# A change to a kernel

A Trainium2 kernel in raw Bass. Each change is traced through the code before it is run; then its result is given, and at the end why.

## The inputs

From the reference program:

~~~python
kernel_name = 'mk_seq_postln_d2_jaxref_r8_f0d519'
~~~

The reference program's inputs, by name, type and shape:

~~~text
L0_attn_x: float32 [4, 1024, 128]
L0_attn_in_proj_w: float32 [772, 128]
L0_attn_conv_w: float32 [512, 4]
L0_attn_conv_b: float32 [512]
L0_attn_dt_bias: float32 [4]
L0_attn_A_log: float32 [4]
L0_attn_D: float32 [4]
L0_attn_norm_w: float32 [256]
L0_attn_out_proj_w: float32 [128, 256]
L0_attn_gate_w: float32 [512, 128]
L0_attn_up_w: float32 [512, 128]
L0_attn_down_w: float32 [128, 512]
L0_attn_mixer_scale: float32 [128]
L0_attn_mlp_scale: float32 [128]
L0_ffn_W: float32 [8, 128, 128]
L0_ffn_b: float32 [8, 128]
L0_ffn_Wg: float32 [8, 128]
L0_ffn_bg: float32 [8]
L1_attn_ln_g: float32 [128]
L1_attn_ln_b: float32 [128]
L1_attn_w_qkv: float32 [128, 384]
L1_attn_b_qkv: float32 [384]
L1_attn_w_rel: float32 [8, 16]
L1_attn_w_out: float32 [128, 128]
L1_attn_b_out: float32 [128]
L1_ffn_w_gate: float32 [128, 8]
L1_ffn_c_fc: float32 [8, 128, 384]
L1_ffn_c_proj: float32 [8, 192, 128]
~~~

## The kernel

This version passes the check below. Parts that the changes do not touch are left out, as marked.

~~~python
from contextlib import ExitStack
import numpy as np
import concourse.bass as bass
from concourse import mybir
F32 = mybir.dt.float32
BF16 = mybir.dt.bfloat16
I32 = mybir.dt.int32
U32 = mybir.dt.uint32
ALU = mybir.AluOpType
ACT = mybir.ActivationFunctionType
AX = mybir.AxisListType
P = 128
# ... lines 13 to 15 left out
NT = L // P
HALF = L // 2
HT = NT // 2
D_INNER = 256
NSTATE = 128
SSM_HEADS = 4
SSM_DIM = D_INNER // SSM_HEADS
TAPS = 4
CONV_TILES = (D_INNER + 2 * NSTATE) // P
# ... lines 25 to 29 left out
HD = D // HEADS
QUAD = 4
# ... lines 32 to 37 left out
OWN_ROWS = len(PARTS) * HD
# ... lines 39 to 41 left out
VSTEP = HD + 1
# ... lines 43 to 57 left out
PROJECTED = [(0, n) for n in range(6)] + [(1, n) for n in range(6)]
CONVOLVED = [i for i, (H, n) in enumerate(PROJECTED) if n < CONV_TILES]
N_PROJ = len(PROJECTED)
N_CONV = len(CONVOLVED)
# ... lines 62 to 74 left out
TURN_NO = {kind_b: i for i, kind_b in enumerate(TURNS)}
# ... lines 76 to 85 left out
def build(nc, t):
    with ExitStack() as ctx:
        def sb(name, shape, dt=F32):
            return ctx.enter_context(nc.sbuf_tensor(name, shape, dt))
# ... lines 90 to 99 left out
        ident = sb("ident", [P, P])
        ident16 = sb("ident16", [P, P], BF16)
        ones = sb("ones", [P, P])
        ones16 = sb("ones16", [P, P], BF16)
        upto = sb("upto", [P, P])
        after = sb("after", [P, P])
# ... lines 106 to 109 left out
        w_in = sb("w_in", [P, 2 * D_INNER + 2 * NSTATE + SSM_HEADS])
        conv_w = sb("conv_w", [P, CONV_TILES, TAPS])
        conv_b = sb("conv_b", [P, CONV_TILES])
        dt_bias = sb("dt_bias", [P, SSM_HEADS])
        a_neg = sb("a_neg", [P, SSM_HEADS])
# ... lines 115 to 130 left out
        w_qkv = sb("w_qkv", [P, 3 * D])
        b_q = sb("b_q", [P, 1])
        b_k = sb("b_k", [P, 1])
        b_v = sb("b_v", [P, D])
        w_proj = sb("w_proj", [P, D])
        b_proj = sb("b_proj", [P, D])
        rel_own = sb("rel_own", [P, 1])
        rel_other = sb("rel_other", [P, 1])
        M_COLS, T_COLS = 16396, 14136
        space = sb("space", [P, M_COLS + T_COLS])
        M, T = space[:, 0:M_COLS], space[:, M_COLS:M_COLS + T_COLS]
        raw = M[:, 0:4108].rearrange("p (f n) -> p f n", f=CONV_TILES)
# ... lines 143 to 152 stand in the diff
        AQ = M[0:SCORE_ROWS + SHIFT_PARTS, 0:8192].bitcast(BF16).rearrange("p (h n) -> p h n", h=HEADS)
        BK = M[0:SCORE_ROWS + SHIFT_PARTS, 8192:16384].bitcast(BF16).rearrange("p (h n) -> p h n", h=HEADS)
        hidT = T[:, 0:4096].rearrange("p (f n) -> p f n", f=HID_TILES)
        junk = T[:, 0:1024].rearrange("p (t d) -> p t d", t=NT)
        x1n = T[:, 2048:3072].rearrange("p (t d) -> p t d", t=NT)
        silu_g = T[:, 4096:5120].rearrange("p (s n) -> p s n", s=2)
        g3T = T[0:3 * E, 5120:5632].bitcast(BF16)
        gT = T[0:E, 5632:6656]
        xs = T[:, 6656:8704].rearrange("p (s n) -> p s n", s=XS_SLOTS)
        qrest = T[:, 1024:2048]
        qf = T[:, 6656:7680]
        kf = T[:, 7680:8704]
# ... lines 165 to 194 left out
        rstd_mix = sb("rstd_mix", [P, NT])
        ss = sb("ss", [P, NT])
        rstd3 = sb("rstd3", [P, NT])
        o_rec = sb("o_rec", [P, HT, QUAD])
        smax = sb("smax", [P, 2, 16])
        shift16 = sb("shift16", [P, SHIFT_PARTS, 16], BF16)
        shiftT = sb("shiftT", [SHIFT_PARTS * 16, P], BF16)
        dtz = sb("dtz", [P, NT, SSM_HEADS])
        dtu = sb("dtu", [P, NT, SSM_HEADS])
        dts = sb("dts", [P, NT, SSM_HEADS])
        dts2 = sb("dts2", [P, NT, SSM_HEADS])
# ... lines 206 to 212 stand in the diff
        hst = sb("hst", [P, 2, SSM_HEADS, SSM_DIM])
        hdec = sb("hdec", [P, SSM_HEADS, SSM_DIM])
        lg = sb("lg", [P, NT, E])
        sc = sb("sc", [P, NT, E])
        red = sb("red", [P, NT])
        top8 = sb("top8", [P, NT, 8])
        idx8 = sb("idx8", [P, NT, 8], U32)
        idxf = sb("idxf", [P, NT, 8])
        pick = sb("pick", [P, TOPK, NT, E])
        pw = sb("pw", [P, TOPK, NT, E])
        gsel = sb("gsel", [P, NT, E])
# ... lines 224 to 239 left out
        def carve(cols):
            place[0] += cols
            assert place[0] <= M_COLS
            return M[:, place[0] - cols:place[0]]
# ... lines 244 to 251 left out
        res = carve(B * NT * TOPK * D).rearrange("p (b t d) -> p b t d", b=B, t=NT)
        fin = carve(B * NT * D).rearrange("p (b t d) -> p b t d", b=B, t=NT)
        fin_mv = carve(4 * NT).rearrange("p (s t k) -> p s t k", s=2, t=NT)
        fin_var = carve(2 * NT).rearrange("p (s t) -> p s t", s=2)
        fin_rstd = carve(2 * NT).rearrange("p (s t) -> p s t", s=2)
        fin_shift = carve(2 * NT).rearrange("p (s t) -> p s t", s=2)
        ex_ids = sb("ex_ids", [P, 2, CAP_TILES], U32)
        ps = ctx.enter_context(nc.psum_tensor("ps", [P, 8, HALF], F32))
        def sem(name):
            return ctx.enter_context(nc.semaphore(name))
        S = type("Stages", (), {n: sem(n) for n in """
# ... lines 263 to 270 stand in the diff
            qk_psum v_psum q_ready k_ready q_part k_part q_rest k_rest v_ready rows_stored v_stored dve_step
            pos_back rows_back0 rows_back1 rows_back2 rows_back3 v_back0 v_back1
            s_psum s_max shift_hi shift_cut shiftT_psum shiftT_sb shift_stored shift_back
            st_psum p_ready pv_done pv_evac pvT_psum o_recip o_ready tbank_free
            oT_psum oT_sb proj_out res_bias x3_kept pick16_ready rank_psum slot_ready row_ids scattered rows_out
            """.split()})
        x_loaded = [sem(f"x_loaded{s}") for s in range(2)]
        v_back = S.v_back0, S.v_back1
        rows_back = S.rows_back0, S.rows_back1, S.rows_back2, S.rows_back3
        ex_loaded = [sem(f"ex_loaded{s}") for s in range(EX_SLOTS)]
        ex_tr, ex_xT_ready, ex_up, ex_silu_ready, ex_hid_ready, ex_down, ex_out_ready, ex_ids_ready, all_scattered = (
# ... lines 282 to 301 left out
        def bank(i):
            return ps[:, i, :]
        def tiles4(i):
            return ps[:, i, :].rearrange("p (t d) -> p t d", t=HT)
        def per_tile(ap):
            return ap.unsqueeze(2).to_broadcast([P, ap.shape[1], D])
# ... lines 308 to 314 left out
        TRB, STUB, SEGB, YB, OUTB = 0, 1, 2, 3, 4
        SB, STB, PVB, TB = 0, 4, 6, 7
        MIX_BANK = OUTB, YB
        def proj_bank(i):
            return OUTB if i % 2 == 0 else YB
# ... lines 320 to 333 left out
        ] + [(d_col[SSM_DIM * (h % 2):SSM_DIM * (h % 2 + 1), h // 2:h // 2 + 1], row(t["D"][h:h + 1], SSM_DIM))
             for h in range(SSM_HEADS)] + [
# ... lines 336 to 347 left out
        LAST_MAMBA = max(s for s, (m, p, q) in enumerate(SLOTS) if m is not None)
        @block.sync
        def _(sp):
# ... lines 351 to 365 left out
            sp.dma_start(expert_in.rearrange("(p c) d -> p c d", p=P),
                         blank[:].unsqueeze(1).to_broadcast([P, E * CAPACITY // P, ROW])).then_inc(S.zero_filled, 16)
# ... lines 368 to 370 left out
            def store_rows(b):
                for s in range(3):
                    sp.wait_ge(S.q_part, 3 * b + s + 1)
                    for n, (qp, kp) in enumerate(PARTS):
# ... lines 375 to 378 left out
                    for n, (qp, kp) in enumerate(PARTS):
# ... lines 380 to 389 left out
            def position_rows():
                sp.wait_ge(S.pos_stored, 2 * 16)
                for n, (qp, kp) in enumerate(PARTS):
                    lo = OWN_ROWS + HD * n
                    sp.dma_start(AQ[lo:lo + HD, :, :], pos_q_parts[qp].unsqueeze(1)
                                 .to_broadcast([HD, HEADS, L])).then_inc(S.pos_back, 16)
                    sp.dma_start(BK[lo:lo + HD, :, :], pos_k_parts[kp]).then_inc(S.pos_back, 16)
                sp.dma_start(BK[SCORE_ROWS:SCORE_ROWS + SHIFT_PARTS].rearrange("p h (r n) -> p (h r) n", n=P),
                             ones16[0:SHIFT_PARTS].unsqueeze(1).to_broadcast([SHIFT_PARTS, HEADS * NT, P])).then_inc(S.pos_back, 16)
            def values_of(b):
                sp.dma_start(v_now[:, b % 2].rearrange("p t n -> p (t n)"), v_rows[b]).then_inc(v_back[b % 2], 16)
            for s, (m, p, q) in enumerate(SLOTS):
# ... lines 402 to 404 left out
                if s == LAST_MAMBA + 1:
                    sp.wait_ge(S.x1_ready, 2 * B)
# ... lines 407 to 461 left out
        def _(pe):
            def transposes(src, dst, done, n=HT):
                for i in range(n):
                    last = nc.tensor.transpose(tile(dst, i), src(i), ident[:])
                last.then_inc(done, 1)
            def tile(a, n):
                return a[:, n * P:(n + 1) * P]
            def mm(out, lhsT, rhs, first=True, last=True):
                return nc.tensor.matmul(out, lhsT, rhs, start=first, stop=last)
            def turned(kind, b):
                return 2 * TURN_NO[kind, b]
            def input_turned(b):
                pe.wait_ge(S.in_norm, 2 * b + 2)
                if b >= 1:
# ... lines 476 to 482 stand in the diff
                pe.wait_ge(S.in_T, 2 * b + 2)
                for i in range(NT):
                    last = mm(bank(TRB)[:, SSM_HEADS * i:SSM_HEADS * i + SSM_HEADS], tile(xinT, i),
                              w_in[:, 768:768 + SSM_HEADS])
                last.then_inc(S.dt_psum, 1)
# ... lines 488 to 494 stand in the diff
                H, n = PROJECTED[i]
                pe.wait_ge(S.in_T, 2 * b + H + 1)
                if i >= 2:
                    pe.wait_ge(S.proj_used, N_PROJ * b + i - 1)
                elif b >= 1:
                    pe.wait_ge(S.x1_ready, 2 * b - 1 + i)
                mm(bank(proj_bank(i)), tile(w_in, (n + 2) % 6), xinT[:, half(H)]).then_inc(S.proj_psum, 1)
            def chunk_front(b, c):
                if c == 0:
                    pe.wait_ge(S.xbc_ready, N_CONV * b + CONV_TILES)
                    pe.wait_ge(S.decay_exp, b + 1)
                if c == HT:
                    pe.wait_ge(S.xbc_ready, N_CONV * b + N_CONV)
                if c >= 1:
                    pe.wait_ge(S.xdt_ready, NT * b + c)
                    pe.wait_ge(S.gm_ready, NT * b + c)
                    pe.wait_ge(S.btok_ready, NT * b + c)
                for i, f in enumerate((0, 1, 2)):
                    nc.tensor.transpose(tile(bank(TRB), i), tile(xbc[:, f], c), ident[:])
                mm(tile(bank(TRB), 3), tile(xbc[:, 2], c), tile(xbc[:, 3], c)).then_inc(S.tr_psum, 1)
# ... lines 515 to 533 stand in the diff
                elif c % 2 == 0:
# ... lines 535 to 547 stand in the diff
                pe.wait_ge(S.sq_ready, HT * b + 2 * H + 2)
# ... lines 549 to 554 stand in the diff
                for i in range(HT):
                    n = H * HT + i
                    for j in range(2):
                        mm(tile(bank(MIX_BANK[H]), i), tile(zg[:, j], n), w_out[:, j], j == 0, j == 1)
                    for j in range(2):
                        last = mm(bank(STUB)[:, n:n + 1], tile(y1[:, j], n), ones[:, 0:1], j == 0, j == 1)
                last.then_inc(S.mix_psum, 1)
            def rows_turned_tail(b):
                for H in range(2):
                    pe.wait_ge(S.normed, 6 * b + 4 + H + 1)
                    if b + 1 < B:
                        pe.wait_ge(*((S.hid_ready, 2 * HID_TILES * (b + 2)), (S.skip_sum, 2 * (b + 2)))[H])
# ... lines 567 to 569 left out
            def qkv(b):
                for i in range(2):
                    for H in range(2):
# ... lines 573 to 578 left out
                        mm(bank(((5, 7), (6, 5))[i][H]), tile(w_qkv, i), xnT[:, half(H)]).then_inc(S.qk_psum, 1)
                for H in range(2):
                    pe.wait_ge(*((S.q_ready, 2 * b + 2), (S.k_ready, 2 * b + 1))[H])
                    for i in range(HT):
                        last = mm(tile(bank((7, 6)[H]), i), tile(xnT, H * HT + i), w_qkv[:, 2 * D:3 * D])
# ... lines 584 to 590 left out
            def hidden(b, n):
# ... lines 592 to 598 left out
                mm(bank(mlp_bank(2 * n)), tile(w_gate, f), xnT[:, half(H)]).then_inc(S.mlp_psum, 1)
                if n >= 1:
                    pe.wait_ge(S.gate_silu, 2 * HID_TILES * b + n)
                mm(bank(mlp_bank(2 * n + 1)), tile(w_up, f), xnT[:, half(H)]).then_inc(S.mlp_psum, 1)
            def down(b, H):
                pe.wait_ge(S.late_ready, N_LATE)
                pe.wait_ge(S.hid_ready, 2 * HID_TILES * b + 2 * HID_TILES - 1 + H)
                for i in range(HT):
                    for f in range(HID_TILES):
                        last = mm(tile(bank(5 + H), i), tile(hidT[:, f], H * HT + i), w_down[:, f], f == 0, f == HID_TILES - 1)
                last.then_inc(S.down_psum, 1)
            def rows_turned_moe(b):
                pe.wait_ge(S.hid_ready, 2 * HID_TILES * (b + 1))
                for H, to in enumerate((7, 5)):
# ... lines 613 to 616 left out
            def route(to, w):
                for i in range(NT):
                    last = mm(bank(to)[:, E * i:E * i + E], tile(xnT, i), w[:])
# ... lines 620 to 626 left out
            def gates_turned(b):
                pe.wait_ge(S.gsel_ready, b + 1)
                for n in range(NT):
                    last = nc.tensor.transpose(bank((7, 5)[n // HT])[0:E, (n % HT) * P:(n % HT + 1) * P], gsel[:, n, :], ident[:])
# ... lines 631 to 636 left out
            def gate_rows(b, k):
# ... lines 638 to 641 left out
                elif k == 1:
# ... lines 643 to 645 left out
                mm(bank(6 + k % 2), pick_rows[:, e, :], g3T[:, half(H)]).then_inc(S.gate_rows, 1)
            def expert_sum(b, k):
                H, e = k // E, k % E
                if e == 0:
# ... lines 650 to 653 left out
                    for i in range(HT):
                        mm(tile(bank(5), i), gT[:, (H * HT + i) * P:(H * HT + i + 1) * P], b_exp[:], i == 0, False)
# ... lines 656 to 658 left out
                for i in range(HT):
                    last = mm(tile(bank(5), i), tile(xs[:, k % XS_SLOTS], i), w_exp[:, e, :], False,
# ... lines 661 to 665 left out
            for m, p, q in SLOTS:
# ... lines 667 to 672 left out
                    rows_turned_mlp(p)
                for n in range(2 * HID_TILES):
                    if p is not None:
                        hidden(p, n)
                    if m is not None:
                        project(m, 4 + n)
                if p is not None:
                    down(p, 0)
                    down(p, 1)
                if m is not None:
                    decay_sums(m)
                    chunk_front(m, 0)
# ... lines 685 to 698 stand in the diff
                            mix_out(m, 0)
                    if p is not None and c == HT:
# ... lines 701 to 708 stand in the diff
                        if c == 1:
                            route0(p)
                        if c == HT:
                            gate_rows(p, 0)
                            gate_rows(p, 1)
                        for k in SUMS_AT.get(c, ()):
                            expert_sum(p, k)
                if m is not None:
                    mix_out(m, 1)
                if p is not None:
                    for k in SUMS_LAST:
                        expert_sum(p, k)
                if m is not None and m + 1 < B:
                    input_turned(m + 1)
            def score_matmul(pair, kh):
# ... lines 724 to 731 left out
                mm(bank(b0 + kh), AQ[0:SCORE_ROWS, head, q0:q0 + P], BK[0:SCORE_ROWS, head, half(kh)]).then_inc(S.s_psum, 1)
# ... lines 733 to 743 left out
            def weight_matmul(unit):
# ... lines 745 to 750 left out
                mm(bank(STB + unit % 2), BK[:, head, kt * P:(kt + 1) * P], AQ[:, head, half(N % 2)]).then_inc(S.st_psum, 1)
            def pv_burst(step):
# ... lines 753 to 759 left out
                for g in range(QUAD):
                    lo = VSTEP * (QUAD * (n // 2) + g)
                    last = mm(bank(PVB)[32 * g:32 * g + 32, :], v_now[:, b % 2, kt, lo:lo + 32],
# ... lines 763 to 771 left out
            def heads_projected(b, H, to):
                pe.wait_ge(S.oT_sb, 2 * b + H + 1)
                for i in range(HT):
                    last = mm(tile(bank(to), i), tile(xnT, H * HT + i), w_proj[:])
# ... lines 776 to 782 left out
            def rank_sums(b, to):
                pe.wait_ge(S.pick16_ready, b + 1)
                m = pick16[:].rearrange("p t e -> p (t e)")
                mm(bank(to)[:, 0:NT * E], before16[:], m)
                mm(bank(to)[:, NT * E:2 * NT * E], ones16[:], m).then_inc(S.rank_psum, 1)
# ... lines 788 to 812 left out
            pe.wait_ge(S.x1_ready, 2 * B)
# ... lines 814 to 857 left out
            def rows_turned(e):
# ... lines 859 to 861 left out
                for i in range(CAP_TILES):
                    last = nc.tensor.transpose(tile(bank(7 * (e % 2)), i), ex_in[:, e % EX_SLOTS, i, 0:D], ident[:])
                last.then_inc(ex_tr, 1)
            def up(e, j):
# ... lines 866 to 869 left out
                for k in range(2):
                    last = mm(bank(1 + 2 * j + k)[0:FFH], cfc[:, e % EX_SLOTS, k * D_GATE + j * FFH:k * D_GATE + (j + 1) * FFH],
                              ex_xT[:, e % 2])
                last.then_inc(ex_up, 1)
            def down1(e):
# ... lines 875 to 878 left out
                for i in range(CAP_TILES):
                    for j in range(2):
                        last = mm(tile(bank(5 + s), i), ex_hid[0:FFH, s, j, i * P:(i + 1) * P], cproj[:, e % EX_SLOTS, j],
# ... lines 882 to 894 left out
        def _(act):
# ... lines 896 to 900 left out
            def xnT_free(kind, b):
# ... lines 902 to 907 left out
                elif kind == "mlp":
                    act.wait_ge(S.mlp_psum, 4 * HID_TILES * (b + 1))
                elif kind == "moe":
# ... lines 911 to 922 left out
                if b >= 1:
                    act.wait_ge(S.in_T_psum, 2 * b)
                    act.wait_ge(S.in_norm, 2 * b)
                squares(xin[:, b % 2], ss_in, S.ss1, xin_n)
            def mixed_squares(b, H):
                act.wait_ge(S.x1_ready, 2 * b + H + 1)
                if b == 0:
                    act.wait_ge(S.parts_cut, 6)
                else:
                    act.wait_ge(S.down_psum, 2 * b)
                    act.wait_ge(S.rstd3_ok, 2 * b - 1 + H)
# ... lines 934 to 941 stand in the diff
            def step_exp(b):
                act.wait_ge(S.dt_abs, b + 1)
                nc.scalar.activation(dtu[:], dts[:], ACT.Exp, scale=-1.0).then_inc(S.dt_u, 1)
            def decays(b):
# ... lines 946 to 952 stand in the diff
                lo = H * HALF
                if i == 0 and b >= 1:
                    act.wait_ge(S.mix_psum, 2 * b)
                    act.wait_ge(S.conv_done, N_CONV * b)
                act.wait_ge(S.proj_psum, N_PROJ * b + i + 1)
                if n < CONV_TILES:
                    nc.scalar.activation(raw[:, n, TAPS - 1 + lo:TAPS - 1 + lo + HALF], bank(proj_bank(i)), ACT.Copy)\
                        .then_inc(S.proj_used, 1)
                else:
                    nc.scalar.activation(zg[:, n - CONV_TILES, half(H)], bank(proj_bank(i)), ACT.Silu).then_inc(S.proj_used, 1)
            def tap(b, j):
                H, f = PROJECTED[CONVOLVED[j]]
                if j == 0:
# ... lines 966 to 972 stand in the diff
                                     scale=conv_w[:, f, 0:1], bias=conv_b[:, f:f + 1]).then_inc(S.tap0, 1)
            def silu_conv(b, j):
                H, f = PROJECTED[CONVOLVED[j]]
                act.wait_ge(S.conv_done, N_CONV * b + j + 1)
                nc.scalar.activation(xbc[:, f, half(H)], xbc[:, f, half(H)], ACT.Silu).then_inc(S.xbc_ready, 1)
            def evac_queries(b):
                for H in range(2):
                    act.wait_ge(S.qk_psum, 4 * b + H + 1)
                    nc.scalar.activation(qf[:, half(H)], bank((5, 7)[H]), ACT.Identity,
                                         scale=float(HD) ** -0.5, bias=b_q[:]).then_inc(S.q_ready, 1)
            def cut_part(b, s):
# ... lines 984 to 996 left out
            def route_exp(nth):
                act.wait_ge(S.route_shift, 2 * nth + 2)
                nc.scalar.activation(sc[:], lg[:], ACT.Exp).then_inc(S.route_exp, 1)
            def evac_gates(b):
                act.wait_ge(S.gT_psum, b + 1)
                for H in range(2):
                    last = nc.scalar.activation(gT[:, half(H)], bank((7, 5)[H])[0:E], ACT.Copy)
                last.then_inc(S.gT_sb, 1)
            def chunk_copy(b, c):
                act.wait_ge(S.tr_psum, NT * b + c + 1)
                act.wait_ge(S.gm_ready, NT * b + c + 1)
                if c >= 2:
                    act.wait_ge(S.stu_psum, (NT - 1) * b + c - 1)
# ... lines 1010 to 1020 stand in the diff
                nc.scalar.activation(y1[:, :, own2], zg[:, :, own2], ACT.Square, scale=float(D_INNER) ** -0.5).then_inc(S.sq_ready, 1)
            input_squares(0)
            act.wait_ge(S.w_early, EARLY_LOADED)
            nc.scalar.activation(a_neg[:], a_neg[:], ACT.Exp).then_inc(S.a_exp, 1)
            act.wait_ge(S.prepared, 1)
            for m, p, q in SLOTS:
                if m is not None:
                    evac_input(m)
                    step_exp(m)
                if p is not None:
                    mixed_squares(p, 1)
# ... lines 1032 to 1040 left out
                    if m is not None:
                        evac_projection(m, 4 + n)
                        if 4 + n in CONVOLVED:
                            tap(m, CONVOLVED.index(4 + n))
                        if n >= 1:
                            silu_conv(m, n - 1)
                if m is not None:
                    silu_conv(m, N_CONV - 1)
                    decays(m)
                    chunk_copy(m, 0)
                if q is not None:
                    act.wait_ge(S.w_late, LATE_LOADED)
# ... lines 1053 to 1060 stand in the diff
                    act.wait_ge(S.w_late, LATE_LOADED)
                    nc.scalar.activation(pick_rows[:].rearrange("k e n -> k (e n)"), pick_in, ACT.Copy).then_inc(S.late_ready, 1)
# ... lines 1063 to 1073 stand in the diff
                        evac_T("moe", p, (7, 5))
                    if p is not None and c == 2:
                        route_exp(p)
                    if q is not None and c < 3:
                        cut_part(q, c)
                    if m is not None and m + 1 < B and c == HT + 1:
                        input_squares(m + 1)
                if m is not None:
                    gated_squares(m, HT - 1)
                    mixed_squares(m, 0)
            def evac_pv(N):
                act.wait_ge(S.pv_done, NT * (N + 1))
# ... lines 1086 to 1121 left out
            for unit in range(32 * HALVES * B):
# ... lines 1123 to 1128 left out
                nc.scalar.activation(prob[:, QUAD * (step % PROB_SETS) + unit % QUAD, :], bank(STB + unit % 2), ACT.Exp)\
# ... lines 1130 to 1175 left out
        def _(pool):
# ... lines 1177 to 1181 left out
            const(g.memset(ident[:], 0.0))
            const(g.memset(upto[:], 1.0))
            const(g.memset(after[:], 1.0))
            const(g.memset(before16[:], 1.0))
            const(g.memset(ident16[:], 0.0))
            const(g.memset(ones[:], 1.0))
# ... lines 1188 to 1193 left out
            const(g.affine_select(out=ident[:], in_=ident[:], compare_op=ALU.not_equal, fill=1.0, **sel))
            const(g.affine_select(out=ident16[:], in_=ident16[:], compare_op=ALU.not_equal, fill=1.0, **sel))
            const(g.affine_select(out=after[:], in_=after[:], compare_op=ALU.is_gt, fill=0.0, **sel))
            flip = dict(channel_multiplier=-1, pattern=[[1, P]], base=0)
            const(g.affine_select(out=upto[:], in_=upto[:], compare_op=ALU.is_ge, fill=0.0, **flip))
# ... lines 1199 to 1217 left out
                    pool.wait_ge(S.in_norm, 2 * b)
                inverse_root(ss_in[:], RMS_EPS, rstd_in[:], S.ss1, NT * b + NT, S.rstd_in_ok, b + 1)
            def mix_root(b, H):
                if b >= 1:
                    pool.wait_ge(S.x1_ready, 2 * b - 1 + H)
                inverse_root(mix_sq[:, own(H)], 1e-5, rstd_mix[:, own(H)], S.mix_var, 2 * b + H + 1, S.mix_rstd, 2 * b + H + 1)
            def mlp_root(b, H):
                if b >= 1:
                    pool.wait_ge(S.xn3, 2 * b - 1 + H)
                inverse_root(ss[:, own(H)], RMS_EPS, rstd3[:, own(H)], S.ss3, NT * b + HT * (H + 1), S.rstd3_ok, 2 * b + H + 1)
            def norm_root(kind, nth, H):
# ... lines 1229 to 1237 stand in the diff
                                av[:, c].unsqueeze(2).to_broadcast([P, SSM_HEADS, P]), ALU.mult).then_inc(S.aU_ready, 1)
            def chunk_decays(b, c):
                pool.wait_ge(S.decay_exp, b + 1)
                pool.wait_ge(S.xdt_ready, NT * b + c + 1)
                if c >= 2:
                    pool.wait_ge(S.stu_psum, (NT - 1) * b + c - 1)
                g.tensor_tensor(xw[:, c % 2], xdt[:, c % 2],
                                decay[:, 0, c].unsqueeze(2).to_broadcast([P, SSM_HEADS, SSM_DIM]),
                                ALU.mult).then_inc(S.xw_ready, 1)
                pool.wait_ge(S.h_ready, NT * b + c + 1)
                g.tensor_tensor(hdec[:], hst[:, c % 2],
                                decay[:, 1, c].unsqueeze(2).to_broadcast([P, SSM_HEADS, SSM_DIM]),
                                ALU.mult).then_inc(S.hdec_ready, 1)
            def skip_rows(b):
                pool.wait_ge(S.x1_ready, 2 * b + 2)
# ... lines 1253 to 1257 left out
            for m, p, q in SLOTS:
                if p is not None:
                    mlp_root(p, 1)
                if m is not None:
                    decays_so_far(m, 0)
                    decays_so_far(m, 1)
                    if m >= 1:
                        pool.wait_ge(S.y_psum, NT * m)
                    g.memset(hst[:, 0], 0.0).then_inc(S.h_ready, 1)
# ... lines 1267 to 1291 left out
            def bias_rows(b):
                pool.wait_ge(S.normed, 6 * b + 6)
                g.tensor_tensor(kept(b), kept(b), b_proj[:].unsqueeze(1).to_broadcast([P, NT, D]), ALU.add).then_inc(S.res_bias, 1)
# ... lines 1295 to 1336 left out
        def _(dve):
# ... lines 1338 to 1365 left out
            def late_preparations():
# ... lines 1367 to 1371 left out
                v.tensor_tensor(w_down[:], w_down[:], mlp_row[:].unsqueeze(1).to_broadcast([P, HID_TILES, D]), ALU.mult)\
# ... lines 1373 to 1400 left out
            def route_logits(nth, at, bias):
                dve.wait_ge(S.route_psum, nth + 1)
                src = bank(at)[:, 0:NT * E].rearrange("p (t e) -> p t e", t=NT)
                if bias is not None:
                    v.tensor_tensor(lg[:], src, bias[:].unsqueeze(1).to_broadcast([P, NT, E]), ALU.add).then_inc(S.route_shift, 1)
# ... lines 1406 to 1408 left out
            def route_shift(nth):
                mine.link(v.tensor_reduce(red[:], lg[:], AX.X, ALU.max))
                v.tensor_tensor(lg[:], lg[:], red[:].unsqueeze(2).to_broadcast([P, NT, E]), ALU.subtract).then_inc(S.route_shift, 1)
            def route_shares(nth):
# ... lines 1413 to 1415 left out
                mine.link(v.tensor_tensor(lg[:], sc[:], red[:].unsqueeze(2).to_broadcast([P, NT, E]), ALU.mult))
# ... lines 1417 to 1424 left out
            def route_picks():
                mine.link(v.tensor_copy(idxf[:], idx8[:]))
                for k in range(TOPK):
                    last = mine.mark(v.tensor_tensor(pick[:, k], iota_e[:].unsqueeze(1).to_broadcast([P, NT, E]),
                                                     idxf[:, :, k:k + 1].to_broadcast([P, NT, E]), ALU.is_equal))
# ... lines 1430 to 1437 left out
            def step_sizes(b):
                dve.wait_ge(S.dt_psum, b + 1)
                if b >= 1:
                    dve.wait_ge(S.cum_psum, b)
                    dve.wait_ge(S.aU_ready, NT * b)
                mine.link(v.tensor_tensor(dtz[:], bank(TRB)[:, 0:32].rearrange("p (t h) -> p t h", t=NT),
                                          dt_bias[:].unsqueeze(1).to_broadcast([P, NT, SSM_HEADS]), ALU.add))
# ... lines 1445 to 1456 left out
                v.tensor_tensor(av[:], dt[:], a_neg[:].unsqueeze(1).to_broadcast([P, NT, SSM_HEADS]), ALU.mult)\
                    .then_inc(S.a_ready, 1)
            def convolve(b, j):
                H, f = PROJECTED[CONVOLVED[j]]
                dve.wait_ge(S.tap0, N_CONV * b + j + 1)
                lo = H * HALF
                out = xbc[:, f, lo:lo + HALF]
                for k in range(1, TAPS):
                    ins = v.scalar_tensor_tensor(out, raw[:, f, lo + k:lo + k + HALF], conv_w[:, f, k:k + 1], out,
# ... lines 1466 to 1470 left out
            def chunk_inputs(b, c):
                dve.wait_ge(S.tr_psum, NT * b + c + 1)
                if c >= 2:
                    dve.wait_ge(S.y_psum, NT * b + c - 1)
                    dve.wait_ge(S.xw_ready, (NT - 1) * b + c - 1)
                elif b >= 1:
                    dve.wait_ge(S.y_psum, NT * b)
                v.tensor_tensor(xdt[:, c % 2], bank(TRB)[:, 0:D_INNER].rearrange("p (h d) -> p h d", h=SSM_HEADS),
                                dt[:, c].unsqueeze(2).to_broadcast([P, SSM_HEADS, SSM_DIM]), ALU.mult)\
                    .then_inc(S.xdt_ready, 1)
                v.tensor_tensor(Gm[:, c % 2], bank(TRB)[:, 3 * P:4 * P], upto[:], ALU.mult).then_inc(S.gm_ready, 1)
            def chunk_carry(b, c):
                dve.wait_ge(S.hdec_ready, (NT - 1) * b + c + 1)
                dve.wait_ge(S.stu_psum, (NT - 1) * b + c + 1)
# ... lines 1485 to 1500 stand in the diff
                if pair == 0:
                    dve.wait_ge(S.xbc_ready, N_CONV * b + N_CONV)
                    dve.wait_ge(S.proj_used, N_PROJ * b + N_PROJ)
                cols = slice(2 * P * pair, 2 * P * pair + 2 * P)
                for j in range(2):
                    v.scalar_tensor_tensor(y1[:, j, cols], xbc[:, j, cols], d_col[:, j:j + 1],
                                           bank(YB)[:, 2 * P * j:2 * P * j + 2 * P], ALU.mult, ALU.add).then_inc(S.y_used, 1)
                dve.wait_ge(S.y_used, NT * b + 2 * pair + 2)
                v.tensor_tensor(zg[:, :, cols], zg[:, :, cols], y1[:, :, cols], ALU.mult).then_inc(S.gated, 1)
            def mix_variance(b, H):
                dve.wait_ge(S.mix_psum, 2 * b + H + 1)
                v.tensor_copy(mix_sq[:, own(H)], bank(STUB)[:, H * HT:H * HT + HT]).then_inc(S.mix_var, 1)
            def mix_norm(b, H):
                dve.wait_ge(S.mix_rstd, 2 * b + H + 1)
# ... lines 1515 to 1517 left out
                for i in range(HT):
# ... lines 1519 to 1523 left out
                    else:
                        ins.then_inc(S.x1_ready, 1)
# ... lines 1526 to 1543 left out
            def gate_parts(b):
                for k in range(TOPK):
                    last = mine.mark(v.tensor_tensor(pw[:, k], pick[:, k], top8[:, :, k:k + 1].to_broadcast([P, NT, E]), ALU.mult))
# ... lines 1547 to 1585 left out
            def evac_values(b, H):
# ... lines 1587 to 1591 left out
                v.tensor_tensor(out, tiles4((7, 6)[H]).rearrange("p t (h d) -> p t h d", h=HEADS),
                                b_v[:].rearrange("p (h d) -> p h d", h=HEADS).unsqueeze(1)
                                .to_broadcast([P, HT, HEADS, HD]), ALU.add).then_inc(S.v_ready, 1)
# ... lines 1595 to 1610 left out
            for m, p, q in SLOTS:
# ... lines 1612 to 1627 left out
                    if p is not None:
                        hidden(p, n)
                    if q is not None and n == 2:
                        for H in range(2):
                            tail_norm(q, H)
                if p is not None:
                    for H in range(2):
                        skip_sum(p, H)
                if m is not None:
                    chunk_inputs(m, 0)
                if q is not None:
                    for H in range(2):
# ... lines 1640 to 1646 stand in the diff
                if m == 0:
# ... lines 1648 to 1659 stand in the diff
                    if m == 0:
                        position_parts(c)
                    if p is not None:
                        if c == 0:
                            for H in range(2):
                                normalise(xa, x2, H, 0, 6 * p + H)
                        if c == 1:
                            route_logits(p, 6, b_route0)
                            route_shift(p)
                        if c == 2:
                            route_shares(p)
                            route_best(range(NT))
                        if c == HT - 1:
                            route_which(range(NT))
                            route_picks()
# ... lines 1675 to 1689 stand in the diff
                    for k in SUMS_LAST:
                        expert_step(p, k)
                if m is not None:
                    mix_norm(m, 0)
                    mix_variance(m, 1)
                if p is not None:
                    expert_added(p, 1)
                if m is not None:
                    mix_norm(m, 1)
            def pair_max(pair):
                N, i = pair // 16, pair % 16
                dve.wait_ge(S.s_psum, 2 * pair + 2)
# ... lines 1702 to 1717 left out
            def outputs(N):
# ... lines 1719 to 1727 left out
                v.tensor_tensor(out, o4[:, :, :, 0:HD], o_rec[:].unsqueeze(3).to_broadcast([P, HT, QUAD, HD]),
# ... lines 1729 to 1914 left out
~~~

## The check

Each version is built for the chip and then run in the instruction-level simulator with its race detector on. The run must end, and the outputs must be finite and agree with the reference within bounds. A version can fail by a data race, a semaphore race, a deadlock, NaN or inf, wrong values, a read of memory that it has not written, or a refusal by the build. The simulator fills memory that was never written with NaN and refuses most reads of bytes that still belong to an earlier tile.

## Change 1, to the kernel above

~~~diff
--- before.py
+++ after.py
@@ -143,10 +143,10 @@
         y1 = raw[:, 0:2, TAPS - 1:TAPS - 1 + L]
         xbc = M[:, 4108:8204].rearrange("p (f n) -> p f n", f=CONV_TILES)
         zg = M[:, 8204:10252].rearrange("p (j n) -> p j n", j=2)
-        xinT = M[:, 10252:11276]
-        EL = M[:, 10252:12300].rearrange("p (s k h n) -> p s k h n", s=2, k=2, h=SSM_HEADS)
+        EL = M[:, 10252:11276].rearrange("p (s h n) -> p s h n", s=2, h=SSM_HEADS)
+        ytok = M[:, 11276:11788].rearrange("p (s h n) -> p s h n", s=2, h=SSM_HEADS)
         Wm = M[:, 12300:13324].rearrange("p (s h n) -> p s h n", s=2, h=SSM_HEADS)
-        Cs = M[:, 13324:14348].rearrange("p (s h n) -> p s h n", s=2, h=SSM_HEADS)
+        xinT = M[:, 13324:14348]
         xdt = M[:, 14348:14860].rearrange("p (s h n) -> p s h n", s=2, h=SSM_HEADS)
         xw = M[:, 14860:15372].rearrange("p (s h n) -> p s h n", s=2, h=SSM_HEADS)
         xin_n = M[:, 15372:16396].rearrange("p (t d) -> p t d", t=NT)
@@ -206,7 +206,7 @@
         dtp = sb("dtp", [P, NT, SSM_HEADS])
         dt = sb("dt", [P, NT, SSM_HEADS])
         av = sb("av", [P, NT, SSM_HEADS])
-        decay = sb("decay", [P, 2, NT, SSM_HEADS])
+        decay = sb("decay", [P, 3, NT, SSM_HEADS])
         aU = sb("aU", [P, 2, SSM_HEADS, P])
         Gm = sb("Gm", [P, 2, P])
         btok = sb("btok", [P, 2, NSTATE])
@@ -263,8 +263,8 @@
             consts prep prepared a_exp w_early w_late late_ready pos_loaded pos_stored parts_cut zero_rows zero_filled v_blank
             ss1 rstd_in_ok in_norm in_T_psum in_T dt_psum dt_abs dt_u a_ready cum_psum decay_exp
             proj_psum proj_used tap0 conv_done xbc_ready
-            aU_ready tr_psum xdt_ready btok_ready gm_ready seg_psum l_ready cs_ready w_ready
-            y_psum stu_psum h_ready hdec_ready xw_ready y_used gated sq_ready mix_psum mix_var mix_rstd x1_ready
+            aU_ready tr_psum xdt_ready btok_ready gm_ready seg_psum l_ready yt_ready w_ready
+            y_psum stu_psum yi_psum h_ready hdec_ready xw_ready y_used gated sq_ready mix_psum mix_var mix_rstd x1_ready
             ss3 rstd3_ok xn3 xT_psum xnT_ready mlp_psum gate_silu hid_ready down_psum res_sum skip_sum
             ln_var ln_rstd eps_added normed route_psum route_shift route_exp
             gsel_ready g3_ready gT_psum gT_sb g3T_psum g3T_sb gate_rows xs_ready xs_used moe_added
@@ -476,7 +476,7 @@
                     pe.wait_ge(S.xdt_ready, NT * b)
                     pe.wait_ge(S.gm_ready, NT * b)
                     pe.wait_ge(S.btok_ready, NT * b)
-                    pe.wait_ge(S.l_ready, 2 * NT * b)
+                    pe.wait_ge(S.l_ready, NT * b)
                 for H, to in enumerate((TRB, SEGB)):
                     transposes(lambda i: xin_n[:, H * HT + i, :], bank(to), S.in_T_psum)
             def step_sizes(b):
@@ -488,7 +488,7 @@
             def decay_sums(b):
                 pe.wait_ge(S.a_ready, b + 1)
                 a32 = av[:].rearrange("p c h -> p (c h)")
-                for i, m in enumerate((after, ones)):
+                for i, m in enumerate((after, ones, upto)):
                     last = mm(bank(TRB)[:, 32 * i:32 * i + 32], m[:], a32)
                 last.then_inc(S.cum_psum, 1)
             def project(b, i):
@@ -515,19 +515,22 @@
             def chunk_after(b, c):
                 pe.wait_ge(S.aU_ready, NT * b + c + 1)
                 if c >= 1:
-                    pe.wait_ge(S.l_ready, 2 * (NT * b + c))
+                    pe.wait_ge(S.l_ready, NT * b + c)
                 mm(bank(SEGB), after[:], aU[:, c % 2].rearrange("p h n -> p (h n)")).then_inc(S.seg_psum, 1)
-            def chunk_spread(b, c):
-                pe.wait_ge(S.l_ready, 2 * (NT * b + c) + 1)
-                mm(bank(SEGB), ones[:], aU[:, c % 2].rearrange("p h n -> p (h n)")).then_inc(S.seg_psum, 1)
             def chunk_state(b, c):
                 if c == 0 and b >= 1:
                     pe.wait_ge(S.mix_var, 2 * b)
                 pe.wait_ge(S.xw_ready, (NT - 1) * b + c + 1)
                 pe.wait_ge(S.btok_ready, NT * b + c + 1)
                 pe.wait_ge(S.h_ready, NT * b + c + 1)
+                if b + c > 0:
+                    pe.wait_ge(S.yt_ready, NT * b + c)
                 mm(bank(STUB)[:, 0:D_INNER], btok[:, c % 2], xw[:, c % 2].rearrange("p h d -> p (h d)"))\
                     .then_inc(S.stu_psum, 1)
+            def chunk_carried(b, c):
+                pe.wait_ge(S.h_ready, NT * b + c + 1)
+                mm(bank(STUB)[:, D_INNER:2 * D_INNER], tile(xbc[:, 3], c), hst[:, c % 2].rearrange("p h d -> p (h d)"))\
+                    .then_inc(S.yi_psum, 1)
             def chunk_out(b, c):
                 if c == 0:
                     pe.wait_ge(S.proj_used, N_PROJ * b + N_PROJ)
@@ -535,13 +538,12 @@
                     pe.wait_ge(S.y_used, NT * b + c)
                 pe.wait_ge(S.xdt_ready, NT * b + c + 1)
                 pe.wait_ge(S.w_ready, NT * b + c + 1)
-                pe.wait_ge(S.cs_ready, NT * b + c + 1)
-                pe.wait_ge(S.h_ready, NT * b + c + 1)
-                for h in range(SSM_HEADS):
-                    lo = SSM_DIM * (h % 2)
-                    out = tile(bank(YB), 2 * (h // 2) + c % 2)[lo:lo + SSM_DIM]
-                    mm(out, xdt[:, c % 2, h], Wm[:, c % 2, h], True, False)
-                    last = mm(out, hst[:, c % 2, h], Cs[:, c % 2, h], False, True)
+                pe.wait_ge(S.yt_ready, NT * b + c + 1)
+                for j in range(2):
+                    out = tile(bank(YB), 2 * j + c % 2)
+                    for h in range(2):
+                        mm(out[SSM_DIM * h:SSM_DIM * h + SSM_DIM], xdt[:, c % 2, 2 * j + h], Wm[:, c % 2, 2 * j + h], True, False)
+                    last = mm(out, ytok[:, c % 2, 2 * j:2 * j + 2].rearrange("p h d -> p (h d)"), ident[:], False, True)
                 last.then_inc(S.y_psum, 1)
             def mix_out(b, H):
                 pe.wait_ge(S.gated, HT * b + 2 * H + 2)
@@ -549,6 +551,7 @@
                 if H == 0:
                     pe.wait_ge(S.late_ready, N_LATE)
                     pe.wait_ge(S.h_ready, NT * b + NT)
+                    pe.wait_ge(S.yt_ready, NT * b + NT)
                 else:
                     pe.wait_ge(S.y_used, NT * b + NT)
                     pe.wait_ge(S.mix_var, 2 * b + 1)
@@ -685,14 +688,13 @@
                     chunk_after(m, 0)
                 if q is not None:
                     rows_turned_tail(q)
-                if m is not None:
-                    chunk_spread(m, 0)
-                if q is not None:
                     qkv(q)
                 for c in range(NT):
                     if m is not None:
                         if c < NT - 1:
                             chunk_state(m, c)
+                        chunk_carried(m, c)
+                        if c < NT - 1:
                             chunk_front(m, c + 1)
                             chunk_after(m, c + 1)
                         else:
@@ -701,8 +703,6 @@
                         gates_turned(p)
                     if m is not None:
                         chunk_out(m, c)
-                        if c < NT - 1:
-                            chunk_spread(m, c + 1)
                     if p is not None:
                         if c == 0:
                             rows_turned_moe(p)
@@ -934,8 +934,7 @@
                 squares(x1[:, own(H)], ss[:, own(H)], S.ss3, junk[:, own(H)])
             def evac_input(b):
                 if b >= 1:
-                    act.wait_ge(S.w_ready, NT * b - 1)
-                    act.wait_ge(S.cs_ready, NT * b - 1)
+                    act.wait_ge(S.proj_psum, N_PROJ * b)
                 for H, at in enumerate((TRB, SEGB)):
                     act.wait_ge(S.in_T_psum, 2 * b + H + 1)
                     nc.scalar.activation(xinT[:, half(H)], bank(at), ACT.Copy).then_inc(S.in_T, 1)
@@ -946,7 +945,8 @@
                 act.wait_ge(S.cum_psum, b + 1)
                 if b >= 1:
                     act.wait_ge(S.hdec_ready, (NT - 1) * b)
-                nc.scalar.activation(decay[:].rearrange("p s c h -> p (s c h)"), bank(TRB)[:, 0:64], ACT.Exp)\
+                    act.wait_ge(S.yt_ready, NT * b)
+                nc.scalar.activation(decay[:].rearrange("p s c h -> p (s c h)"), bank(TRB)[:, 0:96], ACT.Exp)\
                     .then_inc(S.decay_exp, 1)
             def evac_projection(b, i):
                 H, n = PROJECTED[i]
@@ -966,7 +966,7 @@
                     act.wait_ge(S.consts, N_CONSTS)
                     if b >= 1:
                         act.wait_ge(S.y_used, NT * b)
-                        act.wait_ge(S.cs_ready, NT * b)
+                        act.wait_ge(S.yi_psum, NT * b)
                         act.wait_ge(S.tr_psum, NT * b)
                 act.wait_ge(S.proj_used, N_PROJ * b + CONVOLVED[j] + 1)
                 nc.scalar.activation(xbc[:, f, half(H)], raw[:, f, H * HALF:(H + 1) * HALF], ACT.Identity,
@@ -1010,11 +1010,11 @@
                 elif b >= 1:
                     act.wait_ge(S.stu_psum, (NT - 1) * b)
                 nc.scalar.activation(btok[:, c % 2], bank(TRB)[:, 2 * P:3 * P], ACT.Copy).then_inc(S.btok_ready, 1)
-            def chunk_exp(b, c, k):
-                act.wait_ge(S.seg_psum, 2 * (NT * b + c) + k + 1)
+            def chunk_exp(b, c):
+                act.wait_ge(S.seg_psum, NT * b + c + 1)
                 if c >= 2:
-                    act.wait_ge(*((S.w_ready, NT * b + c - 1), (S.cs_ready, NT * b + c - 1))[k])
-                nc.scalar.activation(EL[:, c % 2, k].rearrange("p h n -> p (h n)"), bank(SEGB), ACT.Exp).then_inc(S.l_ready, 1)
+                    act.wait_ge(S.w_ready, NT * b + c - 1)
+                nc.scalar.activation(EL[:, c % 2].rearrange("p h n -> p (h n)"), bank(SEGB), ACT.Exp).then_inc(S.l_ready, 1)
             def gated_squares(b, pair):
                 act.wait_ge(S.gated, HT * b + pair + 1)
                 own2 = slice(2 * P * pair, 2 * P * pair + 2 * P)
@@ -1053,8 +1053,7 @@
                     act.wait_ge(S.late_ready, N_LATE)
                     evac_T("tail", q, (7, 6), scale=ln_g[:], bias=ln_b[:])
                 if m is not None:
-                    chunk_exp(m, 0, 0)
-                    chunk_exp(m, 0, 1)
+                    chunk_exp(m, 0)
                 if q is not None:
                     evac_queries(q)
                 if m == 0:
@@ -1063,11 +1062,9 @@
                 for c in range(NT):
                     if m is not None and c < NT - 1:
                         chunk_copy(m, c + 1)
-                        chunk_exp(m, c + 1, 0)
+                        chunk_exp(m, c + 1)
                     if p is not None and c == HT:
                         evac_gates(p)
-                    if m is not None and c < NT - 1:
-                        chunk_exp(m, c + 1, 1)
                     if m is not None and c in (2, 4, 6):
                         gated_squares(m, c // 2 - 1)
                     if p is not None and c == 0:
@@ -1229,9 +1226,9 @@
                 inverse_root(mv[:, kind, own(H), 1], LN_EPS, rstd[:, kind, own(H)], S.ln_var, nth + 1, S.ln_rstd, nth + 1)
             def decays_so_far(b, c):
                 if c >= 2:
-                    pool.wait_ge(S.seg_psum, 2 * (NT * b + c) - 2)
+                    pool.wait_ge(S.seg_psum, NT * b + c - 1)
                 elif b >= 1:
-                    pool.wait_ge(S.seg_psum, 2 * NT * b)
+                    pool.wait_ge(S.seg_psum, NT * b)
                 if c == 0:
                     pool.wait_ge(S.a_ready, b + 1)
                 g.tensor_tensor(aU[:, c % 2], upto[:].unsqueeze(1).to_broadcast([P, SSM_HEADS, P]),
@@ -1485,16 +1482,20 @@
                 v.tensor_tensor(hst[:, (c + 1) % 2].rearrange("p h d -> p (h d)"), hdec[:].rearrange("p h d -> p (h d)"),
                                 bank(STUB)[:, 0:D_INNER], ALU.add).then_inc(S.h_ready, 1)
             def chunk_weights(b, c):
-                dve.wait_ge(S.l_ready, 2 * (NT * b + c) + 1)
+                dve.wait_ge(S.l_ready, NT * b + c + 1)
                 dve.wait_ge(S.gm_ready, NT * b + c + 1)
-                v.tensor_tensor(Wm[:, c % 2], EL[:, c % 2, 0], Gm[:, c % 2].unsqueeze(1).to_broadcast([P, SSM_HEADS, P]),
+                v.tensor_tensor(Wm[:, c % 2], EL[:, c % 2], Gm[:, c % 2].unsqueeze(1).to_broadcast([P, SSM_HEADS, P]),
                                 ALU.mult).then_inc(S.w_ready, 1)
-            def chunk_outer(b, c):
-                dve.wait_ge(S.l_ready, 2 * (NT * b + c) + 2)
-                if c == HT:
-                    dve.wait_ge(S.xbc_ready, N_CONV * b + N_CONV)
-                v.tensor_tensor(Cs[:, c % 2], xbc[:, 3, c * P:(c + 1) * P].unsqueeze(1).to_broadcast([P, SSM_HEADS, P]),
-                                EL[:, c % 2, 1], ALU.mult).then_inc(S.cs_ready, 1)
+            def chunk_scaled(b, c):
+                dve.wait_ge(S.yi_psum, NT * b + c + 1)
+                if c == 0:
+                    dve.wait_ge(S.decay_exp, b + 1)
+                if c >= 2:
+                    dve.wait_ge(S.y_psum, NT * b + c - 1)
+                elif b >= 1:
+                    dve.wait_ge(S.y_psum, NT * b)
+                v.tensor_tensor(ytok[:, c % 2], bank(STUB)[:, D_INNER:2 * D_INNER].rearrange("p (h d) -> p h d", h=SSM_HEADS),
+                                decay[:, 2, c].unsqueeze(2).to_broadcast([P, SSM_HEADS, SSM_DIM]), ALU.mult).then_inc(S.yt_ready, 1)
             def gate(b, pair):
                 dve.wait_ge(S.w_late, LATE_LOADED)
                 dve.wait_ge(S.y_psum, NT * b + 2 * pair + 2)
@@ -1640,7 +1641,6 @@
                         evac_keys(q, H)
                 if m is not None:
                     chunk_weights(m, 0)
-                    chunk_outer(m, 0)
                 if q is not None:
                     for H in range(2):
                         evac_values(q, H)
@@ -1648,12 +1648,12 @@
                     late_preparations()
                 for c in range(NT):
                     if m is not None and c < NT - 1:
+                        chunk_carry(m, c)
+                        chunk_scaled(m, c)
                         chunk_inputs(m, c + 1)
-                        chunk_carry(m, c)
                         chunk_weights(m, c + 1)
-                        if c < HT:
-                            chunk_outer(m, c + 1)
                     if m is not None and c == NT - 1:
+                        chunk_scaled(m, c)
                         mix_variance(m, 0)
                         if m + 1 < B:
                             input_norm(m + 1)
@@ -1675,15 +1675,11 @@
                             gate_parts(p)
                         if c == HT:
                             evac_parts(p)
-                    if m is not None and c == HT:
-                        chunk_outer(m, c + 1)
                     if p is not None:
                         for k in SUMS_AT.get(c, ()):
                             expert_step(p, k)
                     if q is not None and c < 2:
                         cut_rest(q, c)
-                    if m is not None and HT < c < NT - 1:
-                        chunk_outer(m, c + 1)
                     if m is not None and c % 2 == 1:
                         gate(m, c // 2)
                 if p is not None:
~~~

### Trace

1. The diff, hunk by hunk.
   - Views in `M`: `EL` shrinks to 10252:11276, `ytok` is new at 11276:11788, `xinT` moves to 13324:14348, and `Cs` goes.
   - `decay` grows from 2 to 3 planes.
   - Semaphores: `cs_ready` goes; `yt_ready` and `yi_psum` come.
   - `input_turned` and `chunk_after`: `l_ready` now counts one per chunk.
   - `decay_sums`: a third sum with `upto`, into TRB columns 64:96.
   - PE: `chunk_spread` goes. `chunk_state` waits on `yt_ready`. New `chunk_carried` writes STUB 256:512. `chunk_out` adds `ytok` through `ident`. `mix_out` waits on `yt_ready`.
   - ACT: new waits in `evac_input`, `decays` and `tap`; `chunk_exp` runs once per chunk.
   - Pool: `seg_psum` counts halve.
   - DVE: `chunk_outer` becomes `chunk_scaled`, and the loop now runs carry, scaled, inputs, weights.

2. Is the arithmetic the same? The old factor was `ones` summed over `aU`, where `aU[k,h,l] = upto[k,l]*a[k,h]`, giving the sum of a over k<=l. The new sum uses `upto` as stationary operand: out[l] = sum over k of upto[k,l]*a[k], the same value. `chunk_carried` computes C[:,l] dotted with hst[:,(h d)], token on the partition, so `decay[:, 2, c]` with token on the partition and head on the free axis fits. `ytok` [l, 128] as stationary against `ident` gives [hd, l], the layout of `out`. Values agree.

3. Shapes and places. `decay` holds 3*8*4 = 96 columns, matching `bank(TRB)[:, 0:96]`. TRB is rewritten by `chunk_front(b, 0)` only after `decay_exp`. `EL` is 2*4*128 = 1024 and `ytok` 2*4*64 = 512; they end at 11276 and 11788, below `Wm` at 12300. `xinT` ends at 14348, where `xdt` starts. No overlap appears. `decay` grows by 128 bytes per partition, which is small.

4. Accumulation flags in YB. For j=0 the two `xdt` matmuls start groups on partitions 0:64 and 64:128, which are quadrants 0-1 and 2-3. The `ytok` matmul then has start False over all four, on columns whose bits were just set, so it adds. j=1 clears bits again only after j=0 is complete; the Trainium skill's page on PSUM says that data survives. This closes.

5. Counts. `seg_psum` and `l_ready` are one per chunk: `chunk_exp(b,c)` waits NT*b+c+1, and `decays_so_far(b,2)` waits NT*b+1, the read of slot 0. `chunk_after(b,c)` waits `l_ready` NT*b+c, so SEGB is drained. These are right at c=1, 4 and 7.

6. Reuse of `xinT`: `evac_input(b)` waits `proj_psum` 12*b, all earlier projections, and the dt matmuls are earlier on PE. Old `Cs` readers no longer exist. `EL` slot 0 for b>=1: `chunk_exp(b,0)` follows `seg_psum`, which follows `aU_ready`, which follows `a_ready` from DVE, issued behind the previous `chunk_weights`. The strict FIFO on VectorE together with `y_psum`, which needs `w_ready`, closes it.

7. Reuse of `ytok`: c=2 waits `y_psum` NT*b+1, meaning `chunk_out(0)` done; c=7 waits NT*b+6, meaning `chunk_out(5)`. At c=0, b>=1 it waits NT*b. `decay` is overwritten after `yt_ready` NT*b. Up to c=5, `hst[c%2]`, read by `chunk_carried(c)`, is next written by `chunk_carry(c+1)`, which waits `stu_psum` c+2, a later PE matmul; matmuls complete in order. Closed.

8. Deadlock? c=0: PE runs state(0), carried(0) and front(1). DVE runs carry(0), then scaled(0) on `yi_psum` 1, then inputs(1). c=4: state(4) needs `yt_ready` 4, from scaled(3), which needs `yi_psum` 4 and `y_psum` 2, both earlier on PE. c=7: `mix_out(0)` needs `yt_ready` 8; scaled(7) needs `yi_psum` 8 and `y_psum` 6, already issued. No cycle is visible.

9. STUB is now shared by two outputs: columns 0:256 and 256:512 of one 2 KiB bank, on all quadrants. What keeps PE writes apart from DVE reads? One direction has a guard: `chunk_state(c)` waits `yt_ready` NT*b+c, so `chunk_scaled(c-1)` has left the bank. `mix_out` waits on both `h_ready` and `yt_ready`.

10. Does the other pair have one? PE issues `chunk_state(m, c)`, whose matmul ends in `.then_inc(S.stu_psum, 1)`, and directly after it `chunk_carried(m, c)`, which waits only `pe.wait_ge(S.h_ready, NT * b + c + 1)`. `chunk_state(c)` had already waited for that value, so it holds nothing back. DVE runs `chunk_carry(c)`, which waits `hdec_ready` and `stu_psum` at (NT-1)*b+c+1, then reads `bank(STUB)[:, 0:D_INNER]`. It has no wait on `yi_psum`; that wait stands in `chunk_scaled(c)`, issued after `chunk_carry(c)`.

11. Take b=0, c=0. PE completes state(0), `stu_psum`=1, and streams carried(0) into STUB 256:512. DVE needs `stu_psum` 1 and `hdec_ready` 1. Pool's `hdec_ready` needs `xw_ready` in its own queue, `h_ready` 1 and the decay, none of it dependent on carried(0). So the read of STUB 0:256 and the write of STUB 256:512 are unordered. The same holds for c=1 to 6 in every batch.

12. Could disjoint columns excuse it? The Trainium skill's page on PSUM states that a TensorE write and a VectorE read of one bank × quadrant collide, disjoint columns included, and that guarding goes by bank × quadrant. All 128 partitions are in both accesses. Nor does another path order them: `h_ready` c+2 comes out of `chunk_carry(c)`, but carried(c) waits only for c+1.

13. Weighing: arithmetic, slots, counts and progress hold. The missing order between `chunk_carried(c)` and `chunk_carry(c)` on STUB is structural and recurs seven times per batch, the first at c=0 of batch 0. The forecast is a PSUM bank conflict reported as a data race. The remaining doubt is whether the schedule separates the two in time, since `hdec` on Pool may come late.

Verdict before the run: it fails with a data race (chance of passing: 17 in 100).

### Result

The version failed with a data race.

~~~text
PsumBankConflict: PSUM bank conflict (core 0): DVE READ(ps) and the earlier PE WRITE(ps) both use PSUM bank 1, partitions 0-31, and nothing orders them: the earlier instruction is PE instruction #38 and engine DVE is only synchronized with PE instructions through #37.
Prior Instruction I-503 :  PE Matmult wait:S[h_ready]>=1 out=[dt.float32@ps_set+768:[[4096, 128], [1, 256]]] in=[dt.float32@hst_set:[[512, 128], [1, 256]], dt.float32@space_set+7180:[[30532, 128], [1, 128]]] start_tensor_calc=True stop_tensor_calc=True tile_size=(128, 128) tile_position=(0, 0)  update:S[yi_psum]++1
Current Instruction I-12928 : DVE TensorTensor wait:S[stu_psum]>=1 out=[dt.float32@hst_set+256:[[512, 128], [1, 256]]] in=[dt.float32@hdec_set:[[256, 128], [1, 256]], dt.float32@ps_set+512:[[4096, 128], [1, 256]]] op=AluOpType.add  update:S[h_ready]++1
~~~

## Trying a fix

Steps 10 to 12 found it: I-503 is `chunk_carried(0, 0)`, PE #38, at ps_set+768; I-12928 is `chunk_carry(0, 0)`, reading from +512 behind `stu_psum`, which covers #37 only. The read needs `yi_psum`, as `chunk_scaled` already has.

~~~diff
--- before.py
+++ after.py
@@ -1480,4 +1480,5 @@
                 dve.wait_ge(S.hdec_ready, (NT - 1) * b + c + 1)
                 dve.wait_ge(S.stu_psum, (NT - 1) * b + c + 1)
+                dve.wait_ge(S.yi_psum, NT * b + c + 1)
                 v.tensor_tensor(hst[:, (c + 1) % 2].rearrange("p h d -> p (h d)"), hdec[:].rearrange("p h d -> p (h d)"),
                                 bank(STUB)[:, 0:D_INNER], ALU.add).then_inc(S.h_ready, 1)
~~~

`yi_psum` counts eight per batch, so NT*b+c+1 names `chunk_carried(b, c)`. That matmul needs only `h_ready` NT*b+c+1, given before this carry, so no cycle arises. The next STUB writes follow `h_ready` and `yt_ready`; at c=7, where no `chunk_state` runs, `chunk_out(6)` has already waited for `yt_ready` NT*b+7. A fault elsewhere that this early stop hid is the remaining risk, mostly in the moved views. Chance of passing: 88 in 100.

The patched version passed the check.

The run confirms a cure: the read follows both matmuls, on every chunk with a carry; it was not run on a chip. It gives up the overlap of `chunk_carried(c)` with `chunk_carry(c)`. The `stu_psum` wait is now implied, since PE completes the carried matmul later; its removal was not tested. "That matmul needs only `h_ready`" names its own wait: it also queues behind the waits of `chunk_state(c)`, all met before `stu_psum`.

## Why change 1 failed

The deciding rule is bank × quadrant and not address, from the Trainium skill's page on PSUM. That page measures collisions at disjoint columns too, with mostly wrong data for the reader, so a chip is exposed whenever the accesses overlap in time (not run). The original kernel had only the state product in STUB per chunk, so `stu_psum` sufficed.

The trace in hindsight. The forecast was right. Steps 10 to 12 decided it, and they hold. Step 6 places the dt matmuls before the projections on PE, although their call stands in left-out lines. The result settles the doubt of step 13: the checker asks for an order by semaphores, and a late `hdec_ready` did not hide the missing one. The patched version passed, which agrees with the steps that found the other counts and the order of progress sound.

To carry over. When a matmul is added to a PSUM bank × quadrant that another engine reads, check that it is ordered against each of those reads, even if the columns are disjoint. It serves if the reader waits for the increment of that matmul or of a later one, or if the matmul waits until the read is complete.
